# A change to a kernel

A Trainium2 kernel in Tile for eight cores. Each change is traced through the code before it is run; then its result is given, and at the end why.

## The kernel

This version passes the check below.

~~~python
from concourse import mybir
import concourse.bass as bass
from concourse.masks import make_identity
F32 = mybir.dt.float32
BF = mybir.dt.bfloat16
F16 = mybir.dt.float16
I32 = mybir.dt.int32
A = mybir.AluOpType
AF = mybir.ActivationFunctionType
AX = mybir.AxisListType
RG = [list(range(8))]
NCORE = ("core_a", "core_b", "hbm")
OFF = 1536.0
POTC = float.fromhex("0x1.fffffcp+0") / 127.0
def input_shard_spec():
    return {
        "x": (NCORE, None, None),
        "ctx_768": (NCORE, None, None),
        "L0_ffn_W_fc": (NCORE, None),
        "L0_ffn_B_fc": (NCORE, None),
        "L0_ffn_W_proj": (None, NCORE),
        "L0_ffn_A_proj": (None, NCORE),
    }
def kernel(tc, ins, outs):
    nc = tc.nc
    V, S, G, PE, SP = nc.vector, nc.scalar, nc.gpsimd, nc.tensor, nc.sync
    out = outs[0]
    import contextlib
    with contextlib.ExitStack() as es:
        P = es.enter_context(tc.sbuf_pool(name="const", bufs=1))
        W = es.enter_context(tc.sbuf_pool(name="work", bufs=2))
        psA = es.enter_context(tc.psum_pool(name="psA", bufs=2))
        psB = es.enter_context(tc.psum_pool(name="psB", bufs=4))
        def pa(dt=F32, shape=(128, 2, 512)):
            return psA.tile(list(shape), dt, name="pa", tag="pa")
        def pb(dt=F32, shape=(128, 512)):
            return psB.tile(list(shape), dt, name="pb", tag="pb")
        def const(shape, dt, name):
            return P.tile(shape, dt, name=name)
        xs = const([128, 4, 512], BF, "xs")
        SP.dma_start(out=xs[:], in_=ins["x"][0].rearrange("(t p) d -> p t d", p=128))
        gbr = const([8, 128], BF, "gbr")
        S.dma_start(out=gbr[0:4, :], in_=ins["L0_attn_ln_gamma"].rearrange("(k p) -> k p", p=128))
        S.dma_start(out=gbr[4:8, :], in_=ins["L0_attn_ln_beta"].rearrange("(k p) -> k p", p=128))
        lt = const([128, 1], BF, "lt")
        S.dma_start(out=lt[:], in_=ins["L0_attn_log_temp"][:].partition_broadcast(128))
        AR = es.enter_context(tc.tile_pool(name="arena", bufs=1))
        def at(kb, shape, dt, name):
            return AR.tile(shape, dt, name=name, offset=int(kb * 1024))
        wqkv = at(0, [128, 4, 3072], BF, "wqkv")
        wv_ = ins["L0_attn_w_qkv"].rearrange("(k p) n -> p k n", p=128)
        pid = SP.partition_id()
        wsl = at(116, [128, 4, 384], BF, "wsl")
        SP.dma_start(out=wsl[:], in_=wv_[:, :, bass.ds(pid * 384, 384)])
        for c in range(3):
            SP.dma_start(out=wqkv[:, :, c * 1024:(c + 1) * 1024], in_=wv_[:, :, c * 1024:(c + 1) * 1024])
        wosl = at(119, [128, 512], BF, "wosl")
        SP.dma_start(out=wosl[:], in_=ins["L0_attn_w_out"][bass.ds(pid * 128, 128), :])
        wfc = const([128, 2, 512], BF, "wfc")
        SP.dma_start(out=wfc[:], in_=ins["L0_ffn_W_fc"].rearrange("(t p) i -> p t i", p=128))
        wpj = const([128, 4, 256], BF, "wpj")
        SP.dma_start(out=wpj[:], in_=ins["L0_ffn_W_proj"].rearrange("(t p) f -> p t f", p=128))
        raw = [at(24 + 16 * i, [128, 8, 512], F32, f"raw{i}") for i in range(3)]
        ctx = const([128, 4, 384], BF, "ctx")
        SP.dma_start(out=ctx[:], in_=ins["ctx_768"][0].rearrange("(t p) d -> p t d", p=128))
        Wk = const([128, 3, 512], BF, "Wk")
        Wv = const([128, 3, 512], BF, "Wv")
        Wq = const([128, 4, 512], BF, "Wq")
        Wo = const([128, 4, 512], BF, "Wo")
        for t, n in ((Wk, "Wk"), (Wv, "Wv"), (Wq, "Wq"), (Wo, "Wo")):
            SP.dma_start(out=t[:], in_=ins["L0_xattn_" + n].rearrange("(k p) n -> p k n", p=128))
        afc = const([16, 512], BF, "afc")
        SP.dma_start(out=afc[:], in_=ins["L0_ffn_A_fc"][:])
        apj = const([16, 256], BF, "apj")
        SP.dma_start(out=apj[:], in_=ins["L0_ffn_A_proj"][:])
        bfc = const([128, 2, 16], BF, "bfc")
        SP.dma_start(out=bfc[:], in_=ins["L0_ffn_B_fc"].rearrange("(t p) r -> p t r", p=128))
        bpj = const([128, 4, 16], BF, "bpj")
        SP.dma_start(out=bpj[:], in_=ins["L0_ffn_B_proj"].rearrange("(t p) r -> p t r", p=128))
        wout = at(64, [128, 8, 512], BF, "wout")
        def colvec(name, nt, tag):
            t = const([128, nt], BF, tag)
            with nc.allow_non_contiguous_dma(reason="small bias vectors"):
                G.dma_start(out=t[:], in_=ins[name].rearrange("(t p) -> p t", p=128))
            f = const([128, nt], F32, tag + "f")
            G.tensor_copy(f[:], t[:])
            return f, t
        bqf, _ = colvec("L0_xattn_bq", 4, "bq")
        bkf, _ = colvec("L0_xattn_bk", 4, "bk")
        _, bvb = colvec("L0_xattn_bv", 4, "bv")
        bfcf, _ = colvec("L0_ffn_b_fc", 16, "bfcv")
        bob = const([128, 512], BF, "bob")
        bpb = const([128, 512], BF, "bpb")
        G.dma_start(out=bob[:], in_=ins["L0_xattn_bo"][:].partition_broadcast(128))
        G.dma_start(out=bpb[:], in_=ins["L0_ffn_b_proj"][:].partition_broadcast(128))
        idf = const([128, 128], F32, "idf")
        make_identity(nc, idf[:])
        idb = const([128, 128], BF, "idb")
        idh = const([128, 128], F16, "idh")
        V.tensor_copy(idb[:], idf[:])
        V.tensor_copy(idh[:], idf[:])
        ones = const([128, 128], BF, "ones")
        V.memset(ones[:], 1.0)
        c129 = const([128, 1], BF, "c129")
        V.memset(c129[:], 129.0)
        mhalf = const([128, 4], F32, "mhalf")
        V.memset(mhalf[:], -0.5)
        S.preload_act_table_set("natural_log_exp_and_others")
        def sc(name, n=1):
            return const([128, n], F32, name)
        def pot(dst, src, mul=None):
            if mul is not None:
                V.tensor_scalar(dst, src, mul, 1e-8, A.mult, A.max)
                V.tensor_scalar(dst, dst, POTC, None, A.mult)
            else:
                V.tensor_scalar(dst, src, 1e-8, POTC, A.max, A.mult)
            V.tensor_scalar(dst.bitcast(I32), dst.bitcast(I32), 0x7F800000, None, A.bitwise_and)
        nbar = [0]
        def xpart(src, k, name):
            dst = sc(name, k)
            p = pa(F32, (128, 8, 128)) if k > 4 else pb(F32, (128, 4, 128))
            for i in range(k):
                PE.matmul(p[:, i, :], lhsT=src[:, i:i + 1].to_broadcast([128, 128]), rhs=idf[:], start=True, stop=True)
            V.tensor_reduce(dst[:], p[:, 0:k, :], AX.X, A.max)
            return dst
        def gmax(src, k):
            nbar[0] += 1
            nm = f"gm{nbar[0]}"
            mine = xpart(src, k, nm + "m")
            ev = const([128, 8, k], F32, nm + "e")
            with tc.collective(replica_groups=RG, shared_outs=[ev[:]], sems=1) as cc:
                (recv,) = cc.sems
                cc.remote_dma_broadcast_einops(ev[:], mine[:], remote_sem=recv, repeat="R p f -> S p R f")
                cc.wait_inc(recv, 16, acquire=[ev[:]])
            dst = sc(nm, k)
            V.tensor_reduce(dst[:], ev[:].rearrange("p r k -> p k r"), AX.X, A.max)
            return dst
        junk = const([128, 2048], BF, "junk")
        def absmax(dst, src, eng=None):
            V.tensor_reduce(dst, src, AX.XY if len(src.shape) == 3 else AX.X, A.max, apply_absolute_value=True)
        def posmax(dst, src):
            V.tensor_scalar(junk[:, 0:src.free_size()], src, 1.0, 0.0, A.mult, A.max, accum_out=dst)
        def ln_stats(src, tag, tiles):
            n = len(tiles)
            st = W.tile([128, n, 6], F32, name="st", tag=f"st{n}")
            mv = W.tile([128, n, 2], F32, name="mv", tag=f"mv{n}")
            rs = const([128, n], F32, tag + "rs")
            nb = const([128, n], F32, tag + "nb")
            for i, t in enumerate(tiles):
                V.bn_stats(st[:, i, :], src(t))
                V.bn_aggr(mv[:, i, :], st[:, i, :])
            G.tensor_scalar(rs[:], mv[:, :, 1], 1e-5, None, A.add)
            G.tensor_tensor(rs[:], rs[:], mhalf[:, 0:n], A.pow)
            G.tensor_scalar(nb[:], mv[:, :, 0], -1.0, None, A.mult)
            G.tensor_tensor(nb[:], nb[:], rs[:], A.mult)
            return rs, nb
        pg = pb(BF, (128, 8))
        PE.transpose(pg[:], gbr[:], idb[0:8, 0:8])
        gcol = const([128, 8], F32, "gcol")
        V.tensor_copy(gcol[:], pg[:])
        gm_ = sc("gm_", 2)
        V.tensor_reduce(gm_[:], gcol[:].rearrange("p (a k) -> p a k", a=2), AX.X, A.max, apply_absolute_value=True)
        gmx = xpart(gm_, 2, "gmx")
        gsc = sc("gsc", 2)
        pot(gsc[:], gmx[:])
        V.tensor_scalar(gsc[:], gsc[:], 12582912.0, None, A.mult)
        for i in range(2):
            V.tensor_scalar(gcol[:, 4 * i:4 * i + 4], gcol[:, 4 * i:4 * i + 4], gsc[:, i:i + 1], gsc[:, i:i + 1], A.add, A.subtract)
        xh = at(104, [128, 4, 512], F32, "xh")
        for t in range(4):
            rs, nb = ln_stats(lambda t: xs[:, t, :], f"ln0{t}", [t])
            S.activation(xh[:, t, :], xs[:, t, :], AF.Identity, bias=nb[:], scale=rs[:])
        loc = sc("loc", 2)
        absmax(loc[:, 1:2], wsl[:])
        h = at(96, [128, 4, 512], F32, "h")
        hm = sc("hm", 4)
        for k in range(4):
            p = pb()
            for t in range(4):
                PE.transpose(p[:, t * 128:(t + 1) * 128], xh[:, t, k * 128:(k + 1) * 128], idf[:])
            S.activation(h[:, k, :], p[:], AF.Identity, bias=gcol[:, 4 + k:5 + k], scale=gcol[:, k:k + 1])
            absmax(hm[:, k:k + 1], h[:, k, :])
        V.tensor_reduce(loc[:, 0:1], hm[:], AX.X, A.max)
        g0 = gmax(loc, 2)
        s_hw = sc("s_hw", 2)
        pot(s_hw[:], g0[:, 0:2])
        s_h, s_w = s_hw[:, 0:1], s_hw[:, 1:2]
        i_hw = sc("i_hw", 2)
        V.reciprocal(i_hw[:], s_hw[:])
        i_h = i_hw[:, 0:1]
        bigw = sc("bigw")
        V.tensor_scalar(bigw[:], s_w, 12582912.0, None, A.mult)
        hT = at(112, [128, 4, 512], BF, "hT")
        for k in range(4):
            t16 = W.tile([128, 512], F16, name="h16", tag="t16")
            V.tensor_scalar(t16[:], h[:, k, :], i_h, OFF - 0.5 + 2.0 ** -9, A.mult, A.add)
            V.tensor_scalar(hT[:, k, :], t16[:], OFF, None, A.subtract)
        def transpose4(src, ident, nk, post):
            for k in range(nk):
                p = pb(BF, (128, 512))
                for t in range(4):
                    PE.transpose(p[:, t * 128:(t + 1) * 128], src[:, t, k * 128:(k + 1) * 128], ident[:])
                post(k, p)
        for c in range(6):
            for k in range(4):
                wsl_ = wqkv[:, k, c * 512:(c + 1) * 512]
                (G if c >= 4 else V).tensor_scalar(wsl_, wsl_, bigw[:], bigw[:], A.add, A.subtract)
        rm = sc("rm", 12)
        for i in (0, 1):
            for j in range(0, 8, 2):
                p = pa()
                for u in range(2):
                    c0 = i * 1024 + (j + u) * 128
                    for k in range(4):
                        PE.matmul(p[:, u, :], lhsT=wqkv[:, k, c0:c0 + 128], rhs=hT[:, k, :], start=k == 0, stop=k == 3)
                S.activation(raw[i][:, j:j + 2, :], p[:], AF.Identity)
                absmax(rm[:, i * 4 + j // 2:i * 4 + j // 2 + 1], raw[i][:, j:j + 2, :])
        for t in range(4):
            p = pa()
            for u in range(2):
                c0 = 2048 + u * 512
                for k in range(4):
                    PE.matmul(p[:, u, :], lhsT=hT[:, k, t * 128:(t + 1) * 128], rhs=wqkv[:, k, c0:c0 + 512], start=k == 0, stop=k == 3)
            S.activation(raw[2][:, 2 * t:2 * t + 2, :], p[:], AF.Identity)
            absmax(rm[:, 8 + t:9 + t], raw[2][:, 2 * t:2 * t + 2, :])
        rml = sc("rml", 4)
        absmax(rml[:, 1:2], wosl[:])
        absmax(rml[:, 2:3], wfc[:])
        absmax(rml[:, 3:4], wpj[:])
        V.tensor_reduce(rml[:, 0:1], rm[:], AX.X, A.max)
        g1 = gmax(rml, 4)
        s_q = sc("s_q")
        pot(s_q[:], g1[:, 0:1], s_h)
        i_q = sc("i_q")
        V.reciprocal(i_q[:], s_q[:])
        c1 = sc("c1")
        V.tensor_tensor(c1[:], s_h, i_q[:], A.mult)
        QT = at(72, [128, 8, 512], BF, "QT")
        KT = at(80, [128, 8, 512], BF, "KT")
        VV = at(88, [128, 8, 512], BF, "VV")
        offt = const([128, 1], F32, "offt")
        V.memset(offt[:], OFF - 0.5 + 2.0 ** -11)
        for j in range(8):
            for i, dst in ((0, QT), (1, KT)):
                t16 = W.tile([128, 512], F16, name="t16", tag=f"q16{i}")
                e1, e2 = (V, V) if i == 0 else (G, G)
                if j == 0 and i == 1:
                    S.activation(t16[:], raw[i][:, j, :], AF.Identity, bias=offt[:], scale=c1[:])
                else:
                    e1.tensor_scalar(t16[:], raw[i][:, j, :], c1[:], offt[:], A.mult, A.add)
                e2.tensor_scalar(dst[:, j, :], t16[:], OFF, None, A.subtract)
        for j in range(0, 8, 2):
            t16 = W.tile([128, 2, 512], F16, name="v16", tag="v16")
            G.tensor_scalar(t16[:], raw[2][:, j:j + 2, :], c1[:], offt[:], A.mult, A.add)
            G.tensor_scalar(VV[:, j:j + 2, :], t16[:], OFF, None, A.subtract)
        s_wo = sc("s_wo")
        pot(s_wo[:], g1[:, 1:2])
        bigo = sc("bigo")
        V.tensor_scalar(bigo[:], s_wo[:], 12582912.0, None, A.mult)
        G.dma_start(out=wout[:], in_=ins["L0_attn_w_out"].rearrange("(k p) n -> p k n", p=128))
        tmp = sc("tmp")
        S.activation(tmp[:], lt[:], AF.Exp)
        tmi = const([128, 1], I32, "tmi")
        V.tensor_scalar(tmi[:], tmp[:], 4096.0, -0.4999, A.mult, A.add)
        V.tensor_copy(tmp[:], tmi[:])
        dsc = sc("dsc")
        V.tensor_tensor(dsc[:], s_q[:], s_q[:], A.mult)
        V.tensor_scalar(dsc[:], dsc[:], tmp[:], 32.0 / 4096.0, A.mult, A.mult)
        Y = [at(16 * g, [128, 4, 4, 512], F16, f"Y{g}") for g in range(4)]
        ym = sc("ym", 16)
        for hp in range(8):
            g, hh = divmod(2 * hp, 4)
            for mt in range(4):
                pt = pa()
                for e in range(2):
                    o = e * 64
                    PE.matmul(pt[:, e, :], lhsT=KT[o:o + 64, hp, mt * 128:(mt + 1) * 128], rhs=QT[o:o + 64, hp, :], start=True, stop=True)
                S.activation(Y[g][:, hh:hh + 2, mt, :], pt[:], AF.Identity, scale=1.0 / 32.0)
            for e in range(2):
                yi = Y[g][:, hh + e, :, :].rearrange("p m n -> p (m n)").bitcast(I32)
                ab = W.tile([128, 1024], I32, name="ab", tag="ab")
                V.tensor_scalar(ab[:], yi, 0x7FFF7FFF, None, A.bitwise_and)
                posmax(ym[:, 2 * hp + e:2 * hp + e + 1], ab[:].bitcast(F16))
        ctxT = at(104, [128, 3, 512], BF, "ctxT")
        transpose4(ctx, idb, 3, lambda k, p: S.activation(ctxT[:, k, :], p[:], AF.Identity))
        KX = const([128, 4, 512], BF, "KX")
        VX = const([128, 4, 512], BF, "VX")
        for j in range(4):
            p = pb()
            for k in range(3):
                PE.matmul(p[:], lhsT=Wk[:, k, j * 128:(j + 1) * 128], rhs=ctxT[:, k, :], start=k == 0, stop=k == 2)
            S.activation(KX[:, j, :], p[:], AF.Identity, bias=bkf[:, j:j + 1])
            p = pb()
            for k in range(3):
                PE.matmul(p[:], lhsT=ctxT[:, k, j * 128:(j + 1) * 128], rhs=Wv[:, k, :], start=k == 0, stop=k == 2)
            S.activation(VX[:, j, :], p[:], AF.Identity)
        bx = const([128, 512], F32, "bx")
        p = pb()
        for k in range(4):
            PE.matmul(p[:], lhsT=bvb[:, k:k + 1].to_broadcast([128, 128]), rhs=Wo[:, k, :], start=k == 0, stop=k == 3)
        V.tensor_tensor(bx[:], p[:], bob[:], A.add)
        fsc = sc("fsc", 2)
        V.tensor_scalar(fsc[:], g1[:, 2:4], 1.0 / 127.0, None, A.mult)
        fin = sc("fin", 2)
        V.reciprocal(fin[:], fsc[:])
        fin2 = sc("fin2", 2)
        V.tensor_scalar(fin2[:], fin[:], 2.0, None, A.mult)
        fnb = sc("fnb", 2)
        V.tensor_scalar(fnb[:], fsc[:], -OFF, None, A.mult)
        wfc16 = wfc[:].bitcast(F16)
        V.tensor_scalar(wfc16, wfc[:], fin[:, 0:1], OFF, A.mult, A.add)
        wpj16 = wpj[:].bitcast(F16)
        V.tensor_scalar(wpj16, wpj[:], fin[:, 1:2], OFF, A.mult, A.add)
        p = pb(BF, (128, 1024))
        for t in range(2):
            PE.transpose(p[0:16, t * 128:(t + 1) * 128], bfc[:, t, :], idb[:])
        for t in range(4):
            PE.transpose(p[0:16, 256 + t * 128:256 + (t + 1) * 128], bpj[:, t, :], idb[:])
        bfcT = const([16, 256], BF, "bfcT")
        bpjT = const([16, 512], BF, "bpjT")
        V.tensor_scalar(bfcT[:], p[0:16, 0:256], fin2[0:16, 0:1], None, A.mult)
        V.tensor_scalar(bpjT[:], p[0:16, 256:768], fin2[0:16, 1:2], None, A.mult)
        wfT = const([128, 4, 256], BF, "wfT")
        wpT = const([128, 2, 512], BF, "wpT")
        p = pa(F32, (128, 4, 256))
        for ib in range(4):
            PE.matmul(p[:, ib, :], lhsT=afc[:, ib * 128:(ib + 1) * 128], rhs=bfcT[:], start=ib % 2 == 0, stop=False, skip_group_check=True)
            for t in range(2):
                PE.matmul(p[:, ib, t * 128:(t + 1) * 128], lhsT=wfc16[:, t, ib * 128:(ib + 1) * 128], rhs=idh[:], start=False, stop=True, skip_group_check=True)
        S.activation(wfT[:], p[:], AF.Identity, bias=fnb[:, 0:1], scale=fsc[:, 0:1])
        p = pa(F32, (128, 2, 512))
        for fb in range(2):
            PE.matmul(p[:, fb, :], lhsT=apj[:, fb * 128:(fb + 1) * 128], rhs=bpjT[:], start=True, stop=False, skip_group_check=True)
            for t in range(4):
                PE.matmul(p[:, fb, t * 128:(t + 1) * 128], lhsT=wpj16[:, t, fb * 128:(fb + 1) * 128], rhs=idh[:], start=False, stop=True, skip_group_check=True)
        S.activation(wpT[:], p[:], AF.Identity, bias=fnb[:, 1:2], scale=fsc[:, 1:2])
        yml = sc("yml")
        V.tensor_reduce(yml[:], ym[:], AX.X, A.max)
        g2 = gmax(yml, 1)
        s_d = sc("s_d")
        pot(s_d[:], g2[:], dsc[:])
        i_d = sc("i_d")
        V.reciprocal(i_d[:], s_d[:])
        c3 = sc("c3")
        V.tensor_tensor(c3[:], dsc[:], i_d[:], A.mult)
        eb = sc("eb")
        V.tensor_scalar(eb[:], s_d[:], -(OFF + 127.0), None, A.mult)
        pc = pb(F32, (128, 8))
        for j in range(8):
            for mt in range(4):
                PE.matmul(pc[:, j:j + 1], lhsT=VV[:, 2 * mt + j // 4, (j % 4) * 128:(j % 4) * 128 + 128], rhs=c129[:], start=mt == 0, stop=mt == 3)
        ncor = sc("ncor", 8)
        V.tensor_scalar(ncor[:], pc[:], -1.0, None, A.mult)
        am = sc("am", 16)
        EB = [y[:].bitcast(BF) for y in Y]
        sums = {}
        def expo(hp):
            g, hh = divmod(2 * hp, 4)
            ps = sums[hp] = pb(F32, (128, 8))
            for e in range(2):
                yv = Y[g][:, hh + e, :, :].rearrange("p m n -> p (m n)")
                ev_ = EB[g][:, hh + e, :, :]
                (G if hp else V).tensor_scalar(yv, yv, c3[:], offt[:], A.mult, A.add)
                S.activation(ev_.rearrange("p m n -> p (m n)"), yv, AF.Exp, bias=eb[:], scale=s_d[:])
                for nt in range(4):
                    c = e * 4 + nt
                    for mt in range(4):
                        PE.matmul(ps[:, c:c + 1], lhsT=ev_[:, mt, nt * 128:(nt + 1) * 128], rhs=ones[:, 0:1], start=mt == 0, stop=mt == 3)
        def norm(hp):
            g, hh = divmod(2 * hp, 4)
            rnb = W.tile([128, 8], BF, name="rnb", tag="rnb")
            with nc.allow_low_precision("softmax reciprocal in bf16"):
                V.reciprocal(rnb[:], sums[hp][:])
            p = pa()
            for c in range(8):
                PE.matmul(p[:, c // 4, (c % 4) * 128:(c % 4 + 1) * 128], lhsT=rnb[:, c:c + 1].to_broadcast([128, 128]), rhs=idb[:], start=True, stop=True)
            rb = W.tile([128, 2, 512], BF, name="rb", tag="rb")
            S.activation(rb[:], p[:], AF.Identity)
            for e in range(2):
                ev_ = EB[g][:, hh + e, :, :]
                V.tensor_tensor(ev_, ev_, rb[:, e, :].unsqueeze(1).to_broadcast([128, 4, 512]), A.mult)
                posmax(am[:, 2 * hp + e:2 * hp + e + 1], ev_.rearrange("p m n -> p (m n)"))
        for hp in range(8):
            expo(hp)
            if hp:
                norm(hp - 1)
        norm(7)
        aml = sc("aml")
        V.tensor_reduce(aml[:], am[:], AX.X, A.max)
        g3 = gmax(aml, 1)
        s_a = sc("s_a")
        pot(s_a[:], g3[:])
        i_a = sc("i_a")
        V.reciprocal(i_a[:], s_a[:])
        aoff = sc("aoff")
        V.memset(aoff[:], 128.5 + 2.0 ** -10)
        O = at(96, [128, 8, 512], F32, "O")
        om = sc("om", 8)
        for hp in range(8):
            g, hh = divmod(2 * hp, 4)
            for e in range(2):
                ev_ = EB[g][:, hh + e, :, :].rearrange("p m n -> p (m n)")
                k = "VVPAVVPVAVPVVAPV"[2 * hp + e]
                if k == "P":
                    G.tensor_scalar(ev_, ev_, i_a[:], aoff[:], A.mult, A.add)
                elif k == "A":
                    S.activation(ev_, ev_, AF.Identity, bias=aoff[:], scale=i_a[:])
                else:
                    V.tensor_scalar(ev_, ev_, i_a[:], aoff[:], A.mult, A.add)
            p = pb()
            for mt in range(4):
                for e in range(2):
                    hd = (2 * hp + e) * 64
                    PE.matmul(p[e * 64:e * 64 + 64, :], lhsT=VV[:, 2 * mt + hd // 512, hd % 512:hd % 512 + 64], rhs=EB[g][:, hh + e, mt, :], start=mt == 0, stop=mt == 3)
            S.activation(O[:, hp, :], p[:], AF.Identity, bias=ncor[:, hp:hp + 1])
            absmax(om[:, hp:hp + 1], O[:, hp, :])
        oml = sc("oml")
        V.tensor_reduce(oml[:], om[:], AX.X, A.max)
        g4 = gmax(oml, 1)
        s_aq = sc("s_aq")
        V.tensor_tensor(s_aq[:], s_a[:], s_q[:], A.mult)
        s_o = sc("s_o")
        pot(s_o[:], g4[:], s_aq[:])
        i_o = sc("i_o")
        V.reciprocal(i_o[:], s_o[:])
        c5 = sc("c5")
        V.tensor_tensor(c5[:], s_aq[:], i_o[:], A.mult)
        for k in range(8):
            V.tensor_scalar(wout[:, k, :], wout[:, k, :], bigo[:], bigo[:], A.add, A.subtract)
        OB = at(112, [128, 8, 512], BF, "OB")
        for j in range(0, 8, 2):
            t16 = W.tile([128, 2, 512], F16, name="t16", tag="t16")
            V.tensor_scalar(t16[:], O[:, j:j + 2, :], c5[:], offt[:], A.mult, A.add)
            V.tensor_scalar(OB[:, j:j + 2, :], t16[:], OFF, None, A.subtract)
        pm = sc("pm", 2)
        pp = [pa(), pa()]
        for i in range(2):
            for u in range(2):
                t = i * 2 + u
                for k in range(8):
                    PE.matmul(pp[i][:, u, :], lhsT=OB[:, k, t * 128:(t + 1) * 128], rhs=wout[:, k, :], start=k == 0, stop=k == 7)
            absmax(pm[:, i:i + 1], pp[i][:])
        pml = sc("pml")
        V.tensor_reduce(pml[:], pm[:], AX.X, A.max)
        g5 = gmax(pml, 1)
        s_y = sc("s_y")
        pot(s_y[:], g5[:], s_o[:])
        i_y = sc("i_y")
        V.reciprocal(i_y[:], s_y[:])
        c6 = sc("c6")
        V.tensor_tensor(c6[:], s_o[:], i_y[:], A.mult)
        res = const([128, 4, 512], F32, "res")
        x1 = at(96, [128, 4, 512], BF, "x1")
        x1T = at(100, [128, 4, 512], BF, "x1T")
        QX = at(104, [128, 4, 512], BF, "QX")
        OX = at(108, [128, 4, 512], BF, "OX")
        x2 = at(112, [128, 4, 512], BF, "x2")
        x2T = at(116, [128, 4, 512], BF, "x2T")
        WFT = at(32, [128, 8, 1024], BF, "WFT")
        WPT = at(48, [128, 8, 1024], BF, "WPT")
        for dst, src in ((WFT, wfT), (WPT, wpT)):
            with tc.collective(replica_groups=RG, shared_outs=[dst[:]], sems=1) as cc:
                (recv,) = cc.sems
                cc.remote_dma_broadcast_einops(dst[:], src[:].rearrange("p a b -> p (a b)"), remote_sem=recv, repeat="R p f -> S p R f")
                cc.wait_inc(recv, 16, acquire=[dst[:]])
        blocks = [(0, 2), (2, 2)]
        HT = [at(72 + 8 * b, [128, 16, 256], BF, f"HT{b}") for b in range(2)]
        def norm_T(src, bT, t0, n, tag, add):
            rs, nb = ln_stats(lambda t: res[:, t, :], tag, range(t0, t0 + n))
            for i, t in enumerate(range(t0, t0 + n)):
                S.activation(src[:, t, :], res[:, t, :], AF.Identity, bias=nb[:, i:i + 1], scale=rs[:, i:i + 1])
            for k in range(4):
                p = pb(BF, (128, 1024))
                for i, t in enumerate(range(t0, t0 + n)):
                    PE.transpose(p[:, i * 128:(i + 1) * 128], src[:, t, k * 128:(k + 1) * 128], idb[:])
                V.tensor_copy(bT[:, k, t0 * 128:(t0 + n) * 128], p[:, 0:n * 128])
            for i, t in enumerate(range(t0, t0 + n)):
                G.tensor_scalar(res[:, t, :], res[:, t, :], rs[:, i:i + 1], nb[:, i:i + 1], A.mult, A.add)
                G.tensor_tensor(res[:, t, :], res[:, t, :], add, A.add)
        for b, (t0, n) in enumerate(blocks):
            c0, cn = t0 * 128, n * 128
            for t in range(t0, t0 + n):
                t16 = W.tile([128, 512], F16, name="r16", tag="t16")
                S.activation(t16[:], pp[t // 2][:, t % 2, :], AF.Identity, bias=offt[:], scale=c6[:])
                V.scalar_tensor_tensor(res[:, t, :], t16[:], s_y[:], xs[:, t, :], A.mult, A.add)
            norm_T(x1, x1T, t0, n, f"ln1{b}", bx[:])
            for j in range(4):
                p = pb()
                for k in range(4):
                    PE.matmul(p[:, 0:cn], lhsT=Wq[:, k, j * 128:(j + 1) * 128], rhs=x1T[:, k, c0:c0 + cn], start=k == 0, stop=k == 3)
                if b == 0:
                    S.activation(QX[:, j, c0:c0 + cn], p[:, 0:cn], AF.Identity, bias=bqf[:, j:j + 1])
                else:
                    V.tensor_scalar(QX[:, j, c0:c0 + cn], p[:, 0:cn], bqf[:, j:j + 1], None, A.add)
        last_exp = None
        EX = {}
        def xexp(b, g):
            nonlocal last_exp
            t0, n = blocks[b]
            c0, cn = t0 * 128, n * 128
            E = EX[b, g] = at(8 * g, [128, 4, 4, cn], BF, f"E{b}{g}")
            for hh in range(0, 4, 2):
                for m2 in range(2):
                    pt = pa(F32, (128, 2, 2, 256))
                    for u in range(2):
                        mt = m2 * 2 + u
                        for e in range(2):
                            o = (hh + e) * 32
                            PE.matmul(pt[:, e, u, 0:cn], lhsT=KX[o:o + 32, g, mt * 128:(mt + 1) * 128], rhs=QX[o:o + 32, g, c0:c0 + cn], start=True, stop=True, tile_position=(o, 0))
                    last_exp = S.activation(E[:, hh:hh + 2, 2 * m2:2 * m2 + 2, :].rearrange("p a b c -> p a (b c)"), pt[:, :, :, 0:cn].rearrange("p a b c -> p a (b c)"), AF.Exp, scale=32.0 ** -0.5)
        def xav(b, g):
            t0, n = blocks[b]
            c0, cn = t0 * 128, n * 128
            E = EX[b, g]
            p = pb(F32, (128, 2, 256))
            for w in (1, 0):
                for mt in range(4):
                    for hh in range(4):
                        o = hh * 32
                        lhs = ones[:, 0:32] if w else VX[:, mt, g * 128 + o:g * 128 + o + 32]
                        PE.matmul(p[o:o + 32, w, 0:cn], lhsT=lhs, rhs=E[:, hh, mt, :], start=mt == 0, stop=mt == 3, tile_position=(0, o))
            rx = W.tile([128, 256], F32, name="rx", tag="rb")
            V.reciprocal(rx[:, 0:cn], p[:, 1, 0:cn])
            V.tensor_tensor(OX[:, g, c0:c0 + cn], p[:, 0, 0:cn], rx[:, 0:cn], A.mult)
        every = [at(8 * t, [128, 8, 512], BF, f"every{t}") for t in range(4)]
        ov = out.rearrange("b (t p) d -> t p b d", p=128)
        y = at(96, [128, 4, 512], BF, "y")
        def ffn_in(b):
            t0, n = blocks[b]
            c0, cn = t0 * 128, n * 128
            for t in range(t0, t0 + n):
                p = pb()
                for k in range(4):
                    PE.matmul(p[:], lhsT=OX[:, k, t * 128:(t + 1) * 128], rhs=Wo[:, k, :], start=k == 0, stop=k == 3)
                V.tensor_tensor(res[:, t, :], res[:, t, :], p[:], A.add)
            norm_T(x2, x2T, t0, n, f"ln2{b}", bpb[:])
            for f in range(16):
                p = pb()
                for k in range(4):
                    w0 = k * 256 + (f % 2) * 128
                    PE.matmul(p[:, 0:cn], lhsT=WFT[:, f // 2, w0:w0 + 128], rhs=x2T[:, k, c0:c0 + cn], start=k == 0, stop=k == 3)
                if b == 0:
                    V.tensor_scalar(HT[b][:, f, :], p[:, 0:cn], bfcf[:, f:f + 1], None, A.add)
                else:
                    S.activation(HT[b][:, f, :], p[:, 0:cn], AF.Gelu, bias=bfcf[:, f:f + 1])
        def ffn_out(b):
            t0, n = blocks[b]
            for t in range(t0, t0 + n):
                p = pb()
                for f in range(16):
                    PE.matmul(p[:], lhsT=HT[b][:, f, (t - t0) * 128:(t - t0 + 1) * 128], rhs=WPT[:, f // 2, (f % 2) * 512:(f % 2) * 512 + 512], start=f == 0, stop=f == 15)
                V.tensor_tensor(res[:, t, :], res[:, t, :], p[:], A.add)
                rs, nb = ln_stats(lambda t: res[:, t, :], f"ln3{t}", [t])
                V.tensor_scalar(y[:, t, :], res[:, t, :], rs[:], nb[:], A.mult, A.add)
                with tc.collective(replica_groups=RG, shared_outs=[every[t][:]], sems=1) as cc:
                    (recv,) = cc.sems
                    cc.remote_dma_broadcast_einops(every[t][:], y[:, t, :], remote_sem=recv, repeat="R p f -> S p R f")
                    cc.wait_inc(recv, 16, acquire=[every[t][:]])
                SP.dma_start(out=ov[t], in_=every[t][:])
        units = [(b, g) for b in range(2) for g in range(4)]
        for i, (b, g) in enumerate(units):
            xexp(b, g)
            if i:
                xav(*units[i - 1])
            if i == 4:
                ffn_in(0)
        xav(*units[-1])
        with tc.issue_after(last_exp.ins):
            for f in range(0, 16, 4):
                S.activation(HT[0][:, f:f + 4, :], HT[0][:, f:f + 4, :], AF.Gelu)
            ffn_in(1)
            ffn_out(0)
            ffn_out(1)
~~~

## The check

Each version is built for the chip and then run in the instruction-level simulator with its race detector on. The run must end, and the outputs must be finite and agree with the reference within bounds. A version can fail by a data race, a semaphore race, a deadlock, NaN or inf, wrong values, a read of memory that it has not written, or a refusal by the build. The simulator fills memory that was never written with NaN and refuses most reads of bytes that still belong to an earlier tile. Tile gives a tile its slot at its first write; tiles of one tag take their slots in the order in which the code first writes them, while other ready work may be reordered; a deadlock over slots is found when the kernel is built.

## Change 1, to the kernel above

~~~diff
--- before.py
+++ after.py
@@ -37,6 +37,19 @@
             return psB.tile(list(shape), dt, name="pb", tag="pb")
         def const(shape, dt, name):
             return P.tile(shape, dt, name=name)
+        idf = const([128, 128], F32, "idf")
+        make_identity(nc, idf[:])
+        idb = const([128, 128], BF, "idb")
+        idh = const([128, 128], F16, "idh")
+        V.tensor_copy(idb[:], idf[:])
+        V.tensor_copy(idh[:], idf[:])
+        ones = const([128, 128], BF, "ones")
+        V.memset(ones[:], 1.0)
+        c129 = const([128, 1], BF, "c129")
+        V.memset(c129[:], 129.0)
+        mhalf = const([128, 4], F32, "mhalf")
+        V.memset(mhalf[:], -0.5)
+        S.preload_act_table_set("natural_log_exp_and_others")
         xs = const([128, 4, 512], BF, "xs")
         SP.dma_start(out=xs[:], in_=ins["x"][0].rearrange("(t p) d -> p t d", p=128))
         gbr = const([8, 128], BF, "gbr")
@@ -77,35 +90,20 @@
         SP.dma_start(out=bfc[:], in_=ins["L0_ffn_B_fc"].rearrange("(t p) r -> p t r", p=128))
         bpj = const([128, 4, 16], BF, "bpj")
         SP.dma_start(out=bpj[:], in_=ins["L0_ffn_B_proj"].rearrange("(t p) r -> p t r", p=128))
-        wout = at(64, [128, 8, 512], BF, "wout")
+        wout = at(112, [128, 8, 512], BF, "wout")
         def colvec(name, nt, tag):
             t = const([128, nt], BF, tag)
             with nc.allow_non_contiguous_dma(reason="small bias vectors"):
-                G.dma_start(out=t[:], in_=ins[name].rearrange("(t p) -> p t", p=128))
-            f = const([128, nt], F32, tag + "f")
-            G.tensor_copy(f[:], t[:])
-            return f, t
-        bqf, _ = colvec("L0_xattn_bq", 4, "bq")
-        bkf, _ = colvec("L0_xattn_bk", 4, "bk")
-        _, bvb = colvec("L0_xattn_bv", 4, "bv")
-        bfcf, _ = colvec("L0_ffn_b_fc", 16, "bfcv")
+                SP.dma_start(out=t[:], in_=ins[name].rearrange("(t p) -> p t", p=128))
+            return t, const([128, nt], F32, tag + "f")
+        bqb, bqf = colvec("L0_xattn_bq", 4, "bq")
+        bkb, bkf = colvec("L0_xattn_bk", 4, "bk")
+        bvb, _ = colvec("L0_xattn_bv", 4, "bv")
+        bfcb, bfcf = colvec("L0_ffn_b_fc", 16, "bfcv")
         bob = const([128, 512], BF, "bob")
         bpb = const([128, 512], BF, "bpb")
-        G.dma_start(out=bob[:], in_=ins["L0_xattn_bo"][:].partition_broadcast(128))
-        G.dma_start(out=bpb[:], in_=ins["L0_ffn_b_proj"][:].partition_broadcast(128))
-        idf = const([128, 128], F32, "idf")
-        make_identity(nc, idf[:])
-        idb = const([128, 128], BF, "idb")
-        idh = const([128, 128], F16, "idh")
-        V.tensor_copy(idb[:], idf[:])
-        V.tensor_copy(idh[:], idf[:])
-        ones = const([128, 128], BF, "ones")
-        V.memset(ones[:], 1.0)
-        c129 = const([128, 1], BF, "c129")
-        V.memset(c129[:], 129.0)
-        mhalf = const([128, 4], F32, "mhalf")
-        V.memset(mhalf[:], -0.5)
-        S.preload_act_table_set("natural_log_exp_and_others")
+        SP.dma_start(out=bob[:], in_=ins["L0_xattn_bo"][:].partition_broadcast(128))
+        SP.dma_start(out=bpb[:], in_=ins["L0_ffn_b_proj"][:].partition_broadcast(128))
         def sc(name, n=1):
             return const([128, n], F32, name)
         def pot(dst, src, mul=None):
@@ -143,17 +141,14 @@
         def ln_stats(src, tag, tiles):
             n = len(tiles)
             st = W.tile([128, n, 6], F32, name="st", tag=f"st{n}")
-            mv = W.tile([128, n, 2], F32, name="mv", tag=f"mv{n}")
+            mv = const([128, n, 2], F32, tag + "mv")
             rs = const([128, n], F32, tag + "rs")
-            nb = const([128, n], F32, tag + "nb")
             for i, t in enumerate(tiles):
                 V.bn_stats(st[:, i, :], src(t))
                 V.bn_aggr(mv[:, i, :], st[:, i, :])
             G.tensor_scalar(rs[:], mv[:, :, 1], 1e-5, None, A.add)
             G.tensor_tensor(rs[:], rs[:], mhalf[:, 0:n], A.pow)
-            G.tensor_scalar(nb[:], mv[:, :, 0], -1.0, None, A.mult)
-            G.tensor_tensor(nb[:], nb[:], rs[:], A.mult)
-            return rs, nb
+            return rs, mv[:, :, 0]
         pg = pb(BF, (128, 8))
         PE.transpose(pg[:], gbr[:], idb[0:8, 0:8])
         gcol = const([128, 8], F32, "gcol")
@@ -168,8 +163,8 @@
             V.tensor_scalar(gcol[:, 4 * i:4 * i + 4], gcol[:, 4 * i:4 * i + 4], gsc[:, i:i + 1], gsc[:, i:i + 1], A.add, A.subtract)
         xh = at(104, [128, 4, 512], F32, "xh")
         for t in range(4):
-            rs, nb = ln_stats(lambda t: xs[:, t, :], f"ln0{t}", [t])
-            S.activation(xh[:, t, :], xs[:, t, :], AF.Identity, bias=nb[:], scale=rs[:])
+            rs, mu = ln_stats(lambda t: xs[:, t, :], f"ln0{t}", [t])
+            V.tensor_scalar(xh[:, t, :], xs[:, t, :], mu, rs[:], A.subtract, A.mult)
         loc = sc("loc", 2)
         absmax(loc[:, 1:2], wsl[:])
         h = at(96, [128, 4, 512], F32, "h")
@@ -201,10 +196,12 @@
                 for t in range(4):
                     PE.transpose(p[:, t * 128:(t + 1) * 128], src[:, t, k * 128:(k + 1) * 128], ident[:])
                 post(k, p)
+        nbigw = sc("nbigw")
+        V.tensor_scalar(nbigw[:], bigw[:], -1.0, None, A.mult)
         for c in range(6):
             for k in range(4):
                 wsl_ = wqkv[:, k, c * 512:(c + 1) * 512]
-                (G if c >= 4 else V).tensor_scalar(wsl_, wsl_, bigw[:], bigw[:], A.add, A.subtract)
+                (G if c >= 4 else V).tensor_scalar(wsl_, wsl_, bigw[:], nbigw[:], A.add, A.add)
         rm = sc("rm", 12)
         for i in (0, 1):
             for j in range(0, 8, 2):
@@ -243,21 +240,24 @@
         for j in range(8):
             for i, dst in ((0, QT), (1, KT)):
                 t16 = W.tile([128, 512], F16, name="t16", tag=f"q16{i}")
-                e1, e2 = (V, V) if i == 0 else (G, G)
-                if j == 0 and i == 1:
-                    S.activation(t16[:], raw[i][:, j, :], AF.Identity, bias=offt[:], scale=c1[:])
-                else:
-                    e1.tensor_scalar(t16[:], raw[i][:, j, :], c1[:], offt[:], A.mult, A.add)
-                e2.tensor_scalar(dst[:, j, :], t16[:], OFF, None, A.subtract)
+                e = V if i == 0 or j == 0 else G
+                e.tensor_scalar(t16[:], raw[i][:, j, :], c1[:], offt[:], A.mult, A.add)
+                e.tensor_scalar(dst[:, j, :], t16[:], -OFF, None, A.add)
         for j in range(0, 8, 2):
             t16 = W.tile([128, 2, 512], F16, name="v16", tag="v16")
             G.tensor_scalar(t16[:], raw[2][:, j:j + 2, :], c1[:], offt[:], A.mult, A.add)
-            G.tensor_scalar(VV[:, j:j + 2, :], t16[:], OFF, None, A.subtract)
+            G.tensor_scalar(VV[:, j:j + 2, :], t16[:], -OFF, None, A.add)
         s_wo = sc("s_wo")
         pot(s_wo[:], g1[:, 1:2])
         bigo = sc("bigo")
         V.tensor_scalar(bigo[:], s_wo[:], 12582912.0, None, A.mult)
-        G.dma_start(out=wout[:], in_=ins["L0_attn_w_out"].rearrange("(k p) n -> p k n", p=128))
+        SP.dma_start(out=wout[:], in_=ins["L0_attn_w_out"].rearrange("(k p) n -> p k n", p=128))
+        nbigo = sc("nbigo")
+        V.tensor_scalar(nbigo[:], bigo[:], -1.0, None, A.mult)
+        for k in range(8):
+            G.tensor_scalar(wout[:, k, :], wout[:, k, :], bigo[:], nbigo[:], A.add, A.add)
+        for f, b in ((bqf, bqb), (bkf, bkb), (bfcf, bfcb)):
+            G.tensor_copy(f[:], b[:])
         tmp = sc("tmp")
         S.activation(tmp[:], lt[:], AF.Exp)
         tmi = const([128, 1], I32, "tmi")
@@ -354,37 +354,34 @@
         am = sc("am", 16)
         EB = [y[:].bitcast(BF) for y in Y]
         sums = {}
-        def expo(hp):
-            g, hh = divmod(2 * hp, 4)
-            ps = sums[hp] = pb(F32, (128, 8))
-            for e in range(2):
-                yv = Y[g][:, hh + e, :, :].rearrange("p m n -> p (m n)")
-                ev_ = EB[g][:, hh + e, :, :]
-                (G if hp else V).tensor_scalar(yv, yv, c3[:], offt[:], A.mult, A.add)
-                S.activation(ev_.rearrange("p m n -> p (m n)"), yv, AF.Exp, bias=eb[:], scale=s_d[:])
-                for nt in range(4):
-                    c = e * 4 + nt
-                    for mt in range(4):
-                        PE.matmul(ps[:, c:c + 1], lhsT=ev_[:, mt, nt * 128:(nt + 1) * 128], rhs=ones[:, 0:1], start=mt == 0, stop=mt == 3)
-        def norm(hp):
-            g, hh = divmod(2 * hp, 4)
-            rnb = W.tile([128, 8], BF, name="rnb", tag="rnb")
+        def expo(i):
+            g, hh = divmod(i, 4)
+            ps = sums[i] = pb(F32, (128, 4))
+            yv = Y[g][:, hh, :, :].rearrange("p m n -> p (m n)")
+            ev_ = EB[g][:, hh, :, :]
+            (G if i >= 2 else V).tensor_scalar(yv, yv, c3[:], offt[:], A.mult, A.add)
+            S.activation(ev_.rearrange("p m n -> p (m n)"), yv, AF.Exp, bias=eb[:], scale=s_d[:])
+            for nt in range(4):
+                for mt in range(4):
+                    PE.matmul(ps[:, nt:nt + 1], lhsT=ev_[:, mt, nt * 128:(nt + 1) * 128], rhs=ones[:, 0:1], start=mt == 0, stop=mt == 3)
+        def norm(i):
+            g, hh = divmod(i, 4)
+            rnb = W.tile([128, 4], BF, name="rnb", tag="rnb")
             with nc.allow_low_precision("softmax reciprocal in bf16"):
-                V.reciprocal(rnb[:], sums[hp][:])
-            p = pa()
-            for c in range(8):
-                PE.matmul(p[:, c // 4, (c % 4) * 128:(c % 4 + 1) * 128], lhsT=rnb[:, c:c + 1].to_broadcast([128, 128]), rhs=idb[:], start=True, stop=True)
-            rb = W.tile([128, 2, 512], BF, name="rb", tag="rb")
+                V.reciprocal(rnb[:], sums[i][:])
+            p = pb()
+            for c in range(4):
+                PE.matmul(p[:, c * 128:(c + 1) * 128], lhsT=rnb[:, c:c + 1].to_broadcast([128, 128]), rhs=idb[:], start=True, stop=True)
+            rb = W.tile([128, 512], BF, name="rb", tag="rb")
             S.activation(rb[:], p[:], AF.Identity)
-            for e in range(2):
-                ev_ = EB[g][:, hh + e, :, :]
-                V.tensor_tensor(ev_, ev_, rb[:, e, :].unsqueeze(1).to_broadcast([128, 4, 512]), A.mult)
-                posmax(am[:, 2 * hp + e:2 * hp + e + 1], ev_.rearrange("p m n -> p (m n)"))
-        for hp in range(8):
-            expo(hp)
-            if hp:
-                norm(hp - 1)
-        norm(7)
+            ev_ = EB[g][:, hh, :, :]
+            V.tensor_tensor(ev_, ev_, rb[:].unsqueeze(1).to_broadcast([128, 4, 512]), A.mult)
+            posmax(am[:, i:i + 1], ev_.rearrange("p m n -> p (m n)"))
+        for i in range(16):
+            expo(i)
+            if i:
+                norm(i - 1)
+        norm(15)
         aml = sc("aml")
         V.tensor_reduce(aml[:], am[:], AX.X, A.max)
         g3 = gmax(aml, 1)
@@ -425,21 +422,27 @@
         V.reciprocal(i_o[:], s_o[:])
         c5 = sc("c5")
         V.tensor_tensor(c5[:], s_aq[:], i_o[:], A.mult)
+        OB = at(64, [128, 8, 512], BF, "OB")
+        for j in range(0, 8, 2):
+            t16 = W.tile([128, 2, 512], F16, name="o16", tag="v16")
+            if j < 4:
+                V.tensor_scalar(t16[:], O[:, j:j + 2, :], c5[:], offt[:], A.mult, A.add)
+                V.tensor_scalar(OB[:, j:j + 2, :], t16[:], -OFF, None, A.add)
+            else:
+                S.activation(t16[:], O[:, j:j + 2, :], AF.Identity, bias=offt[:], scale=c5[:])
+                (V if j < 6 else G).tensor_scalar(OB[:, j:j + 2, :], t16[:], -OFF, None, A.add)
+        pm = sc("pm", 4)
+        pp = [pa(), pa()]
+        def oproj(t, k):
+            PE.matmul(pp[t // 2][:, t % 2, :], lhsT=OB[:, k, t * 128:(t + 1) * 128], rhs=wout[:, k, :], start=k == 0, stop=k == 7)
         for k in range(8):
-            V.tensor_scalar(wout[:, k, :], wout[:, k, :], bigo[:], bigo[:], A.add, A.subtract)
-        OB = at(112, [128, 8, 512], BF, "OB")
-        for j in range(0, 8, 2):
-            t16 = W.tile([128, 2, 512], F16, name="t16", tag="t16")
-            V.tensor_scalar(t16[:], O[:, j:j + 2, :], c5[:], offt[:], A.mult, A.add)
-            V.tensor_scalar(OB[:, j:j + 2, :], t16[:], OFF, None, A.subtract)
-        pm = sc("pm", 2)
-        pp = [pa(), pa()]
-        for i in range(2):
-            for u in range(2):
-                t = i * 2 + u
-                for k in range(8):
-                    PE.matmul(pp[i][:, u, :], lhsT=OB[:, k, t * 128:(t + 1) * 128], rhs=wout[:, k, :], start=k == 0, stop=k == 7)
-            absmax(pm[:, i:i + 1], pp[i][:])
+            for t in range(2):
+                oproj(t, k)
+        for t in range(2, 4):
+            for k in range(8):
+                oproj(t, k)
+        for t in range(4):
+            absmax(pm[:, t:t + 1], pp[t // 2][:, t % 2, :])
         pml = sc("pml")
         V.tensor_reduce(pml[:], pm[:], AX.X, A.max)
         g5 = gmax(pml, 1)
@@ -466,16 +469,19 @@
         blocks = [(0, 2), (2, 2)]
         HT = [at(72 + 8 * b, [128, 16, 256], BF, f"HT{b}") for b in range(2)]
         def norm_T(src, bT, t0, n, tag, add):
-            rs, nb = ln_stats(lambda t: res[:, t, :], tag, range(t0, t0 + n))
-            for i, t in enumerate(range(t0, t0 + n)):
-                S.activation(src[:, t, :], res[:, t, :], AF.Identity, bias=nb[:, i:i + 1], scale=rs[:, i:i + 1])
-            for k in range(4):
-                p = pb(BF, (128, 1024))
-                for i, t in enumerate(range(t0, t0 + n)):
-                    PE.transpose(p[:, i * 128:(i + 1) * 128], src[:, t, k * 128:(k + 1) * 128], idb[:])
-                V.tensor_copy(bT[:, k, t0 * 128:(t0 + n) * 128], p[:, 0:n * 128])
-            for i, t in enumerate(range(t0, t0 + n)):
-                G.tensor_scalar(res[:, t, :], res[:, t, :], rs[:, i:i + 1], nb[:, i:i + 1], A.mult, A.add)
+            for t in range(t0, t0 + n):
+                rs, mu = ln_stats(lambda t: res[:, t, :], f"{tag}{t}", [t])
+                V.tensor_scalar(src[:, t, :], res[:, t, :], mu, rs[:], A.subtract, A.mult)
+                p = pb(BF, (128, 4, 128))
+                for k in range(4):
+                    PE.transpose(p[:, k, :], src[:, t, k * 128:(k + 1) * 128], idb[:])
+                if src is x1 and t0 == 0:
+                    S.activation(bT[:, :, t * 128:(t + 1) * 128], p[:], AF.Identity)
+                else:
+                    V.tensor_copy(bT[:, :, t * 128:(t + 1) * 128], p[:])
+                nb = W.tile([128, 1], F32, name="nb", tag="nb")
+                G.tensor_scalar(nb[:], mu, -1.0, rs[:], A.mult, A.mult)
+                G.tensor_scalar(res[:, t, :], res[:, t, :], rs[:], nb[:], A.mult, A.add)
                 G.tensor_tensor(res[:, t, :], res[:, t, :], add, A.add)
         for b, (t0, n) in enumerate(blocks):
             c0, cn = t0 * 128, n * 128
@@ -488,7 +494,7 @@
                 p = pb()
                 for k in range(4):
                     PE.matmul(p[:, 0:cn], lhsT=Wq[:, k, j * 128:(j + 1) * 128], rhs=x1T[:, k, c0:c0 + cn], start=k == 0, stop=k == 3)
-                if b == 0:
+                if b == 0 and j % 2:
                     S.activation(QX[:, j, c0:c0 + cn], p[:, 0:cn], AF.Identity, bias=bqf[:, j:j + 1])
                 else:
                     V.tensor_scalar(QX[:, j, c0:c0 + cn], p[:, 0:cn], bqf[:, j:j + 1], None, A.add)
@@ -550,8 +556,8 @@
                 for f in range(16):
                     PE.matmul(p[:], lhsT=HT[b][:, f, (t - t0) * 128:(t - t0 + 1) * 128], rhs=WPT[:, f // 2, (f % 2) * 512:(f % 2) * 512 + 512], start=f == 0, stop=f == 15)
                 V.tensor_tensor(res[:, t, :], res[:, t, :], p[:], A.add)
-                rs, nb = ln_stats(lambda t: res[:, t, :], f"ln3{t}", [t])
-                V.tensor_scalar(y[:, t, :], res[:, t, :], rs[:], nb[:], A.mult, A.add)
+                rs, mu = ln_stats(lambda t: res[:, t, :], f"ln3{t}", [t])
+                V.tensor_scalar(y[:, t, :], res[:, t, :], mu, rs[:], A.subtract, A.mult)
                 with tc.collective(replica_groups=RG, shared_outs=[every[t][:]], sems=1) as cc:
                     (recv,) = cc.sems
                     cc.remote_dma_broadcast_einops(every[t][:], y[:, t, :], remote_sem=recv, repeat="R p f -> S p R f")
~~~

### Trace

1. Hunks in order.
 - Identity, `ones`, `c129`, `mhalf` and the table preload move to the front.
 - `wout` moves from arena 64 to 112 KiB. Bias loads move from `G` to `SP`, and their F32 copies move later.
 - `ln_stats`: `mv` becomes a const tile and the mean is returned. `xh` is made on `V`.
 - `wqkv` rounding adds `nbigw`. The QT, KT and VV offsets add `-OFF`; KT at j=0 goes to `V`.
 - The `wout` load moves to `SP`, with its rounding and the F32 bias copies on `G` behind it.
 - The softmax goes per head: `sums` is (128,4), the broadcast tile uses `pb`, and `rb` is [128,512].
 - OB moves to 64 and its scratch tile shares tag `v16`. The out projection is interleaved and `pm` has 4 columns.
 - `norm_T` goes per tile, with a new tag `nb`. QX is split by `j % 2`. The final `y` uses the mean.

2. Moved constants. `make_identity(nc, idf[:])` needs only `idf`, and the copies to `idb` and `idh` follow it. The first reader is `PE.transpose(pg[:], gbr[:], idb[0:8, 0:8])`, still later. Nothing in the block names a later tile.

3. Is `wout` at 112 free when it is written?
 - It covers 112..120: 8*512*2 = 8 KiB.
 - hT holds 112..116, wsl 116..119, wosl 119..120. `xh` ends at 112.
 - hT is last read by the `raw[2]` matmuls at t=3, wsl by `absmax(loc[:, 1:2], wsl[:])`, wosl by `absmax(rml[:, 1:2], wosl[:])`. All three stand before the new `SP.dma_start(out=wout[:], ...)`.
 - The `at()` call for wout stands before hT's. The slot is given at the first write, so hT goes first. The E tiles likewise are created after `every` and written before it.
 - The next tenants of 112..120 are x2 and x2T, first written in `ffn_in(0)`, after the last `oproj` reads wout.
 This region is consistent.

4. Could the SP wait for that region close a cycle? The DMA waits on PE and V readers. Their inputs come from SP loads issued earlier in the code, and from `g0` for hT. SP has no later load that those readers need; the next printed SP DMA is the store to `ov[t]`. No cycle appears.

5. Are the bias loads legal on SP? The tiles are BF. The Trainium skill's DMA page ties a cast to the GpSimd path, so an F32 source would fail on SP. The DRAM dtype is not printed. gamma, beta, log_temp and all the weights already load into BF through SP or S, and wout's source is already loaded by SP into `wosl`. The printed lines give no sign that the biases differ; this stays a small residue. Descriptor counts are small: b_fc has 2048 two-byte runs in all, far below 65,535 per engine.

6. Who writes bqf, bkf and bfcf? `for f, b in ((bqf, bqb), (bkf, bkb), (bfcf, bfcb))` copies each on `G`, before KX reads `bkf`, QX reads `bqf` and `ffn_in` reads `bfcf`. The unpack order is right: colvec returns `t, f`, and `bvb, _` takes the BF tile that the `bx` matmul uses. The bv F32 tile is never written, and never read either.

7. `ln_stats`. `mv[:, :, 0]` with n=1 is a [128,1] F32 operand, the same dtype as `rs`, so the two pointer scalars agree. (x-mu)*rs equals x*rs - mu*rs up to fp32 rounding. Const names are ln00..ln03, ln100, ln101, ln112, ln113, ln200, ln201, ln212, ln213, ln30..ln33, each with "mv" or "rs". All differ, so a bufs=1 pool does not reuse one. Every call now has n=1; tag `st1` rotates over two slots with V as its only user.

8. Rounding forms. Adding bigw and then -bigw is the same fp32 arithmetic as add and subtract. Adding -1536 to an F16 integer value is exact. For KT at j=0, `e` is V for both steps. `nbigw` and `nbigo` are written just before their loops.

9. Is wout rounded once? The old loop before OB is removed; the new one on `G` runs k=0..7 in place after the load, with SBUF operands only. `bigo` comes from `s_wo`, computed just above. Once, then.

10. Softmax indices, by hand.
 - i=0: g=0, hh=0. i=5: g=1, hh=1. i=15: g=3, hh=3. `am[:, i]` covers 0..15.
 - For head i the columns nt=0..3 each complete their mt group before the next `start`, so clearing the bank's bits spoils no open group. In `norm` each matmul is a group of its own.
 - `yv` and `ev_` are 2-byte views of the same bytes, written elementwise in place as before.

11. Can tag `pb` with 4 slots lock? The first-write order is s0, s1, n0, s2, n1, s3, n2 and so on.
 - s0..s2 and n0 fill four slots. n1 wants s0's slot, freed by `V.reciprocal(rnb[:], sums[i][:])` at i=0, which needs only s0.
 - s3 takes the slot of s1 or n0. n0 is freed by the `rb` activation, which reads what the matmuls on rnb wrote, and rnb is already made.
 - At the end, n15 needs slots whose readers all precede it.
 Each wait points to earlier code, so the order runs through. `rb` and `rx` are both 1 KiB in one tag.

12. OB at 64..72. The earlier tenant is raw2 (56..72), last read by the VV conversion; Y3 ends at 64 and QT begins at 72. Nothing later is placed at 64..72. `o16` matches the VV scratch in shape and dtype. j=0 and 2 run on V, j=4 on S then V, j=6 on S then G; all operands are SBUF. O is last read here, before x1 (96) is written.

13. Does interleaving t=0 and 1 break accumulation? pp[0] is [128,2,512] F32: t=0 fills one 2 KiB bank and t=1 the next. The PSUM page says `first_mm` clears one bank only, so the two open groups are independent. t=2 and 3 run in sequence in pp[1]. `absmax(pm[:, t:t + 1], ...)` fills all four columns that the reduction reads. Both `pa` slots stay held until the block loop's activations; `pa` next appears in `xexp`, after those reads.

14. `norm_T`. Four 128-column BF transposes fill p as [128,4,128], 1 KiB in one bank, in even contiguous runs. The copy into `bT[:, :, t * 128:(t + 1) * 128]` has the same shape. For b=1, t=2,3 fill columns 256..512, and the Wq matmul reads `c0:c0 + cn` = 256:512. `G.tensor_scalar(nb[:], mu, -1.0, rs[:], A.mult, A.mult)` gives -mu*rs, with one immediate and one pointer scalar. G rewrites `res[:, t, :]` after V has read it; that write-after-read is a dependency Tile tracks. Do consecutive G instructions need a cross-core wait here? All stay on the same partitions, and Tile emits the waits regardless.

15. Space: `t16` falls from 2 KiB to 1 KiB per buffer and `rb` likewise. The added const tiles are a few small ones. No growth of note, and the arena still ends at 120 KiB.

16. Weighing. No fault was followed to a failure. The riskiest new access is the wout DMA into 112..120, over hT, wsl and wosl; it closes because their last readers stand before `SP.dma_start(out=wout[:], ...)`. The residues are the unseen bias dtype and the builder's handling of an unused const tile. The forecast is that the version will pass.

Verdict before the run: it passes the check (chance of passing: 86 in 100).

### Result

The version passed the check.

## Why change 1 passed

A near version deadlocked:

~~~text
concourse.bass_interp.DeadlockException: Deadlock detected!
Tile O_1436 (needed by I-1449, InstActivation from kernel.py::412) is waiting for a slot of tag 'offset=98304 bytes=16384 bufs=1 align_bytes=32' of pool 'arena' (bufs=1); live tiles on the bytes of that tag's free slots: wout_167.
Tile pb_1492 (needed by I-1493, InstMatmult from kernel.py::411) is waiting for a slot of tag 'pb' (without tag= or offset=, a tile's tag is its name) of pool 'psB' (bufs=4); all of that tag's slots are held by pb_1440, pb_1453, pb_1466, pb_1479.
If the tiles on a line above must be live at the same time, raise bufs= for their tag or give some of them another tag.
[cut]
~~~

From that version to this one:

~~~diff
--- before.py
+++ after.py
@@ -91,5 +91,5 @@
         bpj = const([128, 4, 16], BF, "bpj")
         SP.dma_start(out=bpj[:], in_=ins["L0_ffn_B_proj"].rearrange("(t p) r -> p t r", p=128))
-        wout = at(108, [128, 8, 512], BF, "wout")
+        wout = at(112, [128, 8, 512], BF, "wout")
         def colvec(name, nt, tag):
             t = const([128, nt], BF, tag)
~~~

The easiest place to break was the new address of `wout`. It is 8*512*2 = 8192 bytes per partition and is first written by the `SP.dma_start` that follows `bigo`, the same place in the code as the `G.dma_start` it replaces and well before `O`, then read until the last `oproj`. So it is live throughout the life of `O = at(96, [128, 8, 512], F32, "O")`, which takes 8*512*4 = 16384 bytes, 96 to 112 KiB. `wout = at(112, ...)` takes 112 to 120 and only touches that end.

The near version put it at 108, so 108 to 116 shared 4 KiB with `O`. Its message shows this: `O_1436` wants "offset=98304 bytes=16384", with `wout_167` live on those bytes. `wout` is released after `oproj`, which reads OB, which is made from `O`: a cycle. The full `pb` tag follows from it, likely because each `p` in that loop waits for the `S.activation` into `O`.

At 112 the earlier tenants hT, wsl and wosl have had their last reads before the load in code order, and OB has moved to 64 to 72, where raw2 is finished. x2 and x2T come after `oproj`. The rule, that overlapping arena tiles cannot be live together, comes from the message.

On a chip. No chip run of this version is shown, and a pass in the simulator leaves that open.

The trace in hindsight. The forecast was right. Step 3 decided it by walking the tenants of 112 to 120, and step 16 named the same load as the riskiest access. The gap is that neither measured `wout` against `O`, the neighbour ending at 112 KiB that is live at the same time; step 12 mentions `O` only for its last read. The closing reason therefore covers the earlier tenants but not the overlap that the near version ran into. Step 5 rested on the unprinted dtype of the bias inputs; the pass settles that the build accepts those loads on SP, and also the unused F32 tile for bv and the `pb` slot order of step 11.

To carry over. When a tile is moved to another fixed arena offset, compute its byte range and compare it with every tile live between its first write and its last read, not only with the earlier tenants of the new bytes.
